# A change to a kernel

A Trainium2 kernel in raw Bass. Each change is traced through the code before it is run; then its result is given, and at the end why.

## The inputs

From the reference program:

~~~python
kernel_name = 'mk_vit_tower_cls_d1_tok_img768_r4_8ad60f'
~~~

The reference program's inputs, by name, type and shape:

~~~text
x: float32 [64, 3, 224, 224]
cls_tok: float32 [1, 1, 192]
L0_tok_W: float32 [192, 768]
L0_tok_b: float32 [192]
L0_attn_W_in: float32 [192, 768]
L0_attn_conv_w: float32 [4, 384, 384]
L0_attn_conv_b: float32 [384]
L0_attn_W_x: float32 [384, 32]
L0_attn_W_dt: float32 [384, 384]
L0_attn_b_dt: float32 [384]
L0_attn_A_log: float32 [384, 16]
L0_attn_D: float32 [384]
L0_attn_W_out: float32 [384, 192]
L0_attn_gamma: float32 [192]
L0_attn_beta: float32 [192]
L0_ffn_switch_w: float32 [192, 8]
L0_ffn_switch_b: float32 [8]
L0_ffn_w1: float32 [8, 192, 768]
L0_ffn_b1: float32 [8, 768]
L0_ffn_w2: float32 [8, 768, 192]
L0_ffn_b2: float32 [8, 192]
~~~

## The kernel

This version passes the check below. Parts that the changes do not touch are left out, as marked.

~~~python
from contextlib import ExitStack
import concourse.bass as bass
from concourse import mybir
F32 = mybir.dt.float32
I32 = mybir.dt.int32
BF16 = mybir.dt.bfloat16
U32 = mybir.dt.uint32
ALU = mybir.AluOpType
ACT = mybir.ActivationFunctionType
AX = mybir.AxisListType
ds = bass.ds
P = 128
IMAGES = 64
PAIRS = IMAGES // 2
PATCHES = 196
L = PATCHES + 1
TOK = IMAGES * L
N2 = 2 * L
H0 = 99
HSTEP = L - H0
DIM = 192
DLO = DIM - P
PD = 768
KP = PD // P
INNER = 384
MB = INNER // P
NS = 16
LEAD = 3
TAPS = 4
E = 8
FF = 768
KF = FF // P
CAP = int(1.25 * TOK / E)
COLS = 2 * IMAGES
TS = 256
TILES = TOK // TS + E
SLOTS = TILES * TS
GRING = 4
FULL = TILES // GRING * GRING
SC = SLOTS // P
NOBODY = 1 << 15
BISECT = 29
EPS = 1e-5
A_BUFS, B_BUFS = 4, 8
FOLDED = range(6)
SUMS = NS - len(FOLDED)
C_ON_POOL = (0, 2, 4, 6, 8, 10)
C_ON_DVE = tuple(s for s in range(NS) if s not in C_ON_POOL)
PIECES = (0, 2, 3)
POOL_SET = 8 + 2 * GRING
def need(eng, sem, count):
    if not isinstance(count, int) or count > 0:
        eng.wait_ge(sem, count)
def sums_until(s):
    return s + 1 - sum(1 for k in FOLDED if 2 * k <= s)
def build(nc, x, cls_tok, tok_w, tok_b, w_inx, w_zlo, w_zhi, conv_w, conv_b, w_x, w_dt, b_dt, a_log, d_skip, w_out, gamma,
          beta, sw_w, sw_b, w_pack, w1_hi, b2, out):
    rows_dram = nc.dram_tensor("rows_scratch", (TOK, 2 * DIM), F32, kind="Internal").ap()
    slot_dram = nc.dram_tensor("slot_scratch", (SLOTS, 1), I32, kind="Internal").ap()
    gate_dram = nc.dram_tensor("gate_scratch", (TOK, 2), F32, kind="Internal").ap()
    with ExitStack() as ctx:
        def sb(name, shape, dt=F32):
            return ctx.enter_context(nc.sbuf_tensor(name, shape, dt))
        def sem(name):
            return ctx.enter_context(nc.semaphore(name))
        ident = sb("ident", [P, P])
        wtok = sb("wtok", [P, KP, DIM])
        v_lo = sb("v_lo", [P, TAPS, INNER])
        v_hi = sb("v_hi", [P, 2, INNER])
        wz_lo = sb("wz_lo", [P, INNER])
        wz_hi = sb("wz_hi", [DLO, INNER])
        wx = sb("wx", [P, MB, 4, 2 * NS])
        pick = sb("pick", [P, 2 * NS, P], BF16)
# ... lines 74 to 88 left out
        at = [0]
        def carve(parts, *shape):
            n = 1
            for k in shape:
                n *= k
            v = arena[0:parts, at[0]:at[0] + n]
            at[0] += n + n % 2
            if len(shape) == 2:
                v = v.rearrange("p (a b) -> p a b", a=shape[0])
            elif len(shape) == 3:
                v = v.rearrange("p (a b c) -> p a b c", a=shape[0], b=shape[1])
            elif len(shape) == 4:
                v = v.rearrange("p (a b c d) -> p a b c d", a=shape[0], b=shape[1], c=shape[2])
            return v
# ... lines 103 to 130 left out
        at[0] = 0
# ... lines 132 to 149 left out
        before = carve(H0, H0)
# ... lines 151 to 157 left out
        lo_c, hi_c = carve(H0, E), carve(H0, E)
        gates = carve(H0, COLS, 2)
        tile_no = carve(1, TILES)
        tile_cmp = carve(1, TILES, E)
        tile_ex = carve(1, TILES).bitcast(I32)
        slot_id = carve(P, SC).bitcast(I32)
        sidx = [carve(H0, 8).bitcast(I32) for _ in range(2)]
        sval = [carve(H0, 8).bitcast(I32) for _ in range(2)]
        gidx = [carve(P, 2).bitcast(I32) for _ in range(GRING)]
        pidx = [carve(P, 2).bitcast(I32) for _ in range(2)]
        grow = [carve(P, 2, 2 * DIM) for _ in range(GRING)]
        ggate = [carve(P, 2, 2) for _ in range(GRING)]
        wp = [carve(P, FF + KF * DIM + KF) for _ in range(2)]
        w1h = [carve(DLO, FF) for _ in range(2)]
        b2r = [carve(P, DIM) for _ in range(2)]
        g_lo = [carve(P, TS) for _ in range(2)]
        g_hi = [carve(DLO, TS) for _ in range(2)]
        hid = [carve(P, KF, TS) for _ in range(2)]
        mo = [carve(P, 2, DIM) for _ in range(2)]
        mt = [carve(P, 2, DIM) for _ in range(2)]
        assert max(a_end, at[0]) <= 42400, (a_end, at[0])
        pb = [ctx.enter_context(nc.psum_tensor(f"bank{i}", [P, 512], F32)) for i in range(8)]
        ps_y = pb[0:3]
        ps_b, ps_c = pb[3:5]
        ps_k = pb[5:7]
        ps_t = pb[7]
        ps_g = pb[3:5]
        s_const = sem("consts_landed")
        s_taps = sem("raw_taps_landed")
        s_pool0 = sem("pool_consts_set")
        s_dve0 = sem("dve_consts_set")
        s_nega = sem("neg_a_ready")
        s_clsrow = sem("class_row_landed")
        s_pick = sem("pick_clear")
        s_vmm = sem("tap_product_done")
        s_vcopy = sem("tap_copied")
        s_patch = sem("patches_landed")
        s_tokmm = sem("tok_product_done")
        s_hres = sem("residual_copied")
        s_h = sem("h_ready")
# ... lines 198 to 255 left out
        s_ranked = sem("rank_products_done")
        s_tie = sem("ties_ready")
        s_cnt = sem("bisect_counts_ready")
        s_bis = sem("bisect_totals_ready")
        s_fill = sem("slots_cleared")
        s_desti = sem("slots_of_tokens_ready")
        s_dest = [sem(f"slot_batch_ready{i}") for i in range(2)]
        s_scat = [sem(f"slot_ids_scattered{i}") for i in range(2)]
        s_tex = sem("tile_experts_ready")
        s_slot = sem("slot_ids_landed")
        s_gate = sem("gates_ready")
        s_gated = sem("gates_stored")
        s_w = [sem(f"expert_weights_landed{i}") for i in range(2)]
        s_gidx0 = sem("first_gather_ids_ready")
        s_gidx = [sem(f"gather_ids_ready{i}") for i in range(GRING)]
        s_gat = [sem(f"rows_gathered{i}") for i in range(GRING)]
        s_mtr = sem("tile_transposed")
        s_mtc = sem("tile_transposes_copied")
        s_m1 = sem("hidden_product_done")
        s_hid = sem("hidden_ready")
        s_m2 = sem("expert_product_done")
        s_keepx = sem("kept_input_ready")
        s_mbias = sem("expert_bias_added")
        s_mo = [sem(f"tile_rows_ready{i}") for i in range(GRING)]
        s_put = [sem(f"tile_rows_stored{i}") for i in range(2)]
        CLEAR = 5
        CONSTS = 20
        BC, DT, Z = MB, MB + 1, 2 * MB + 1
        def bank(t):
            return ps_k[t - Z] if Z <= t < Z + 2 else ps_t
        def o_tile(c):
            return ps_k[c // 2][0:H0, (c % 2) * DIM:(c % 2 + 1) * DIM]
        def c_used(eng, n, s):
            if s in C_ON_POOL:
                need(eng, s_cc, len(C_ON_POOL) * n + C_ON_POOL.index(s) + 1)
            else:
                need(eng, s_mul, len(C_ON_DVE) * n + C_ON_DVE.index(s) + 1)
        def c_applied(eng, n, s):
            if s in C_ON_POOL:
                need(eng, s_mulp, len(C_ON_POOL) * n + C_ON_POOL.index(s) + 1)
            else:
                need(eng, s_mul, len(C_ON_DVE) * n + C_ON_DVE.index(s) + 1)
        block = ctx.enter_context(nc.Block())
        @block.sync
        def _(sp):
            for dst, src in (
                (wtok[:, :, :], tok_w), (wz_lo[:, :], w_zlo), (wz_hi[:, :], w_zhi), (wdt[:, :, :], w_dt),
                (wout[:, :, :], w_out), (cb[:, :], conv_b), (bdt[:, :], b_dt), (dsk[:, :], d_skip), (neg_a[:, :, :], a_log),
                (tok_bias[:, 0, :], tok_b.partition_broadcast(H0)), (tok_bias[:, 1, :], tok_b.partition_broadcast(H0)),
                (gam[:, :], gamma.partition_broadcast(H0)), (bet[:, :], beta.partition_broadcast(H0)),
                (sww_lo[:, :], sw_w[0:P, :]), (sww_hi[:, :], sw_w[P:DIM, :]), (swb[:, :], sw_b.partition_broadcast(H0)),
                *((wx[:, :, c, :], w_x) for c in range(4)),
            ):
                sp.dma_start(dst, src).then_inc(s_const, 16)
            sp.dma_start(raw_taps, conv_w).then_inc(s_taps, 16)
            sp.dma_start(raw_win, w_inx).then_inc(s_taps, 16)
            sp.wait_ge(s_const, 16 * CONSTS)
            sp.dma_start(tok_bias[0:1, 0, :], cls_tok).then_inc(s_clsrow, 16)
            def load_patches(n):
                need(sp, s_tokmm, 2 * n)
                sp.dma_start(patches[:, :, :, 1:L], x[ds(n, 1)].rearrange("o p k b n -> (o p) k b n")
                             if not isinstance(n, int) else x[n]).then_inc(s_patch, 16)
            def store_rows(n, r):
                sp.wait_ge(s_rows, n + 1)
                t = rows_dram[ds(n * N2, N2), :].rearrange("(b t) d -> t b d", b=2)
                v = rows[r].rearrange("p (b f) d -> p b f d", f=2)
                sp.dma_start(t[0:H0], v[:, :, 0, :]).then_inc(s_stored[r], 16)
                sp.dma_start(t[H0:L], v[1:H0, :, 1, :]).then_inc(s_stored[r], 16)
            def body(i, r, tok):
                if tok:
                    load_patches(i + 2)
                if not isinstance(i, int) or i >= 1:
                    store_rows(i - 1, 1 - r)
            sp.wait_ge(s_dve0, 1)
            load_patches(0)
            load_patches(1)
            for i in range(4):
                body(i, i % 2, True)
            with sp.Fori(4, PAIRS - 3, 2) as i:
                body(i, 0, True)
                body(i + 1, 1, True)
            body(PAIRS - 2, 0, False)
            body(PAIRS - 1, 1, False)
            store_rows(PAIRS - 1, 1)
            for b in range(2):
                sp.wait_ge(s_scat[b], 16 * COLS // 2)
            sp.wait_ge(s_fill, 16)
            sp.dma_start(slot_id, slot_dram.rearrange("(p c) o -> p (c o)", p=P)).then_inc(s_slot, 16)
            def load_expert(k, r):
                need(sp, s_m2, 2 * (k - 1))
                need(sp, s_mbias, k - 1)
                e = sp.value_load(tile_ex[0:1, ds(k, 1)], min_val=0, max_val=E - 1)
                sp.dma_start(wp[r], w_pack[ds(e, 1)].rearrange("o p n -> (o p) n")).then_inc(s_w[r], 16)
                sp.dma_start(w1h[r], w1_hi[ds(e, 1)].rearrange("o p n -> (o p) n")).then_inc(s_w[r], 16)
                sp.dma_start(b2r[r], b2[ds(e, 1), :].rearrange("o n -> (o n)").partition_broadcast(P)).then_inc(s_w[r], 16)
            sp.wait_ge(s_tex, 1)
            load_expert(0, 0)
            load_expert(1, 1)
            def gates_out():
                sp.wait_ge(s_gate, 1)
                g = gate_dram.rearrange("(b t) w -> t b w", t=L)
                v = gates.rearrange("p (b f) w -> p b f w", f=2)
                sp.dma_start(g[0:H0], v[:, :, 0, :]).then_inc(s_gated, 16)
                sp.dma_start(g[H0:L], v[1:H0, :, 1, :]).then_inc(s_gated, 16)
            gates_out()
            with sp.Fori(2, TILES - 2, 2) as k:
                load_expert(k, 0)
                load_expert(k + 1, 1)
            load_expert(TILES - 1, 0)
            for r in range(2):
                sp.wait_ge(s_stored[r], 16 * PAIRS)
                sp.wait_ge(s_put[r], 32 * ((TILES + 1 - r) // 2))
            sp.wait_ge(s_gated, 32)
        @block.gpsimd
        def _(pool):
            pool.memset(ident[:, :], 0.0).then_inc(s_pool0, 1)
            pool.memset(minus_half[:, :], -0.5).then_inc(s_pool0, 1)
            pool.wait_ge(s_pool0, 2)
            pool.affine_select(out=ident[:, :], in_=ident[:, :], compare_op=ALU.not_equal, fill=1.0, base=0,
                               pattern=[[-1, P]], channel_multiplier=1).then_inc(s_pool0, 1)
            def rstd(n, which):
                s_in, mv, rs, nb, s_out = ((s_ve1, mv1, rs1, nb1, s_rs1), (s_ve2, mv2, rs2, nb2, s_rs2),
                                           (s_ve3, mv3, rs3, nb3, s_rs3))[which - 1]
                pool.wait_ge(s_in, n + 1)
                pool.tensor_tensor(rs[:, :], mv[:, :, 1], minus_half[0:H0, :], ALU.pow).then_inc(s_pow[which - 1], 1)
                pool.wait_ge(s_pow[which - 1], n + 1)
                pool.tensor_tensor(nb[:, :], mv[:, :, 0], rs[:, :], ALU.mult).then_inc(s_out, 1)
            def times_c(n, s):
                x = C_ON_POOL.index(s)
                pool.wait_ge(s_scan, NS * n + s + 1)
                pool.wait_ge(s_cc, len(C_ON_POOL) * n + x + 1)
                v = hb[s % B_BUFS]
                pool.tensor_tensor(v[:, :, :], v[:, :, :], c_copy[x].unsqueeze(1).to_broadcast([P, MB, N2]),
                                   ALU.mult).then_inc(s_mulp, 1)
            def rest_bc(n, r):
                pool.wait_ge(s_gev, 10 * n + BC + 1)
                pool.tensor_tensor(bcf, bcf, bc3[r], ALU.subtract).then_inc(s_bcrest, 1)
            def fold(n, k):
                c_applied(pool, n, 2 * k)
                c_applied(pool, n, 2 * k + 1)
                a, b = hb[2 * k % B_BUFS], hb[(2 * k + 1) % B_BUFS]
                pool.tensor_tensor(b[:, :, :], a[:, :, :], b[:, :, :], ALU.add).then_inc(s_fold, 1)
            def apply_gamma(n, r):
                pool.wait_ge(s_onorm, n + 1)
                v = rows[r][:, :, 0:DIM]
                pool.tensor_tensor(v, v, gam[:, :].unsqueeze(1).to_broadcast([H0, 4, DIM]), ALU.mult).then_inc(s_gam, 1)
            def gate_y(n, r):
                pool.wait_ge(s_yev, MB * (n + 1))
                pool.wait_ge(s_z, n + 1)
                pool.tensor_tensor(y[:, :, :], y[:, :, :], xz[r][:, MB:2 * MB, :], ALU.mult).then_inc(s_ysz, 1)
            def add_beta(n):
                pool.wait_ge(s_hres, n + 1)
                pool.tensor_tensor(hres[:, :, :], hres[:, :, :], bet[:, :].unsqueeze(1).to_broadcast([H0, 4, DIM]),
                                   ALU.add).then_inc(s_hbeta, 1)
            def add_residual(n, r):
                pool.wait_ge(s_gam, n + 1)
                pool.wait_ge(s_hbeta, n + 1)
                pool.tensor_tensor(rows[r][:, :, 0:DIM], rows[r][:, :, 0:DIM], hres[:, :, :], ALU.add).then_inc(s_h2, 1)
            def softplus_rest(n, r):
                pool.wait_ge(s_spe, n + 1)
                pool.tensor_tensor(spv[:, :, :], spv[:, :, :], spe[:, :, :], ALU.add).then_inc(s_spd, 1)
                pool.wait_ge(s_spd, n + 1)
                pool.wait_ge(s_spt, n + 1)
                pool.tensor_tensor(spv[:, :, :], spv[:, :, :], delta[r][:, :, :], ALU.subtract).then_inc(s_spc, 1)
            def make_du(n, r):
                pool.wait_ge(s_delta, n + 1)
                need(pool, s_bx, NS * (n - 1))
                pool.tensor_tensor(du[r][:, :, :], delta[r][:, :, :], xz[r][:, 0:MB, :], ALU.mult).then_inc(s_du, 1)
# ... lines 424 to 496 left out
            def scatter(u, r):
                pool.wait_ge(s_fill, 16)
                pool.wait_ge(s_dest[r], u)
                for c in range(8):
                    pool.indirect_dma_start(
                        out=slot_dram, out_offset=bass.IndirectOffsetOnAxis(ap=sidx[r][:, c:c + 1].bitcast(U32), axis=0),
                        in_=sval[r][:, c:c + 1], in_offset=None, bounds_check=last_slot, oob_is_err=False,
                    ).then_inc(s_scat[r], 16)
# ... lines 505 to 507 left out
            def gather(g, u):
# ... lines 509 to 513 left out
                for f in range(2):
                    i = bass.IndirectOffsetOnAxis(ap=gidx[g][:, f:f + 1].bitcast(U32), axis=0)
                    pool.indirect_dma_start(out=grow[g][:, f, :], out_offset=None, in_=rows_dram, in_offset=i,
                                            bounds_check=last_token, oob_is_err=False).then_inc(s_gat[g], 16)
                    pool.indirect_dma_start(out=ggate[g][:, f, :], out_offset=None, in_=gate_dram, in_offset=i,
                                            bounds_check=last_token, oob_is_err=False).then_inc(s_gat[g], 16)
            def put(g, u):
                r = g % 2
                pool.wait_ge(s_gated, 32)
                pool.wait_ge(s_mo[g], u)
                for f in range(2):
                    pool.indirect_dma_start(
                        out=out, out_offset=bass.IndirectOffsetOnAxis(ap=pidx[r][:, f:f + 1].bitcast(U32), axis=0),
                        in_=mo[r][:, f, :], in_offset=None, bounds_check=last_token, oob_is_err=False,
                    ).then_inc(s_put[r], 16)
# ... lines 529 to 539 left out
        def _(act):
            act.wait_ge(s_const, 16 * CONSTS)
            act.activation(neg_a[:, :, :], neg_a[:, :, :], ACT.Exp).then_inc(s_nega, 1)
            act.wait_ge(s_nega, 1)
            act.activation(neg_a[:, :, :], neg_a[:, :, :], ACT.Copy, scale=-1.0).then_inc(s_nega, 1)
            def decays(n, r, s):
                b = s % A_BUFS
# ... lines 547 to 553 left out
            def copy_residual(n, r):
                need(act, s_h2, n)
                act.wait_ge(s_h, n + 1)
                act.activation(hres[:, :, :], h[r][:, :, :], ACT.Copy).then_inc(s_hres, 1)
            def normalise(n, dst, src, rs, nb, s_rs, s_out):
                act.wait_ge(s_rs, n + 1)
                for c in range(4):
                    ins = act.activation(dst(c), src(c), ACT.Identity, scale=rs[:, c:c + 1], bias=nb[:, c:c + 1])
                ins.then_inc(s_out, 1)
            def front_norm(n, r):
                need(act, s_trf, 2 * n)
                normalise(n, lambda c: hn[:, c, :], lambda c: h[r][:, c, :], rs1, nb1, s_rs1, s_hn)
            def out_norm(n, r):
                need(act, s_stored[r], 16 * (n - r))
                normalise(n, lambda c: rows[r][:, c, 0:DIM], o_tile, rs2, nb2, s_rs2, s_onorm)
            def row_norm(n, r):
                need(act, s_trb, 2 * (n - 1))
                normalise(n, lambda c: rows[r][:, c, DIM:2 * DIM], lambda c: rows[r][:, c, 0:DIM], rs3, nb3, s_rs3, s_rows)
            def copy_front_t(n, b):
                act.wait_ge(s_trf, 2 * n + b + 1)
                if b == 0:
                    need(act, s_gmm, 10 * n)
                act.activation(t_lo[:, b, 1:L + 1], ps_k[b][:, 0:L], ACT.Copy)
                act.activation(t_hi[0:DLO, b, 1:L + 1], ps_k[b][0:DLO, L:2 * L], ACT.Copy)
                act.activation(t_hi[DLO:P, b, 0:L], ps_k[b][0:DLO, L:2 * L], ACT.Copy).then_inc(s_trf_copied, 1)
            def copy_c(n, s):
                x = C_ON_POOL.index(s)
                act.wait_ge(s_cb, NS * n + s + 1)
                need(act, s_mulp, len(C_ON_POOL) * (n - 1) + x + 1)
                act.activation(c_copy[x], ps_c[:, 0:N2], ACT.Copy).then_inc(s_cc, 1)
            def copy_product(n, r, t):
                act.wait_ge(s_gmm, 10 * n + t + 1)
# ... lines 586 to 607 left out
            def middle_bc(n, r):
                act.wait_ge(s_bcrest, n + 1)
                act.activation(bc3[r][DLO:P], bcf[DLO:P], ACT.Copy).then_inc(s_bcmid, 1)
            def silu_x(n, r):
                act.wait_ge(s_gev, 10 * n + BC)
                act.activation(xz[r][:, 0:MB, :], xz[r][:, 0:MB, :], ACT.Silu).then_inc(s_x, 1)
            def silu_z(n, r):
                act.wait_ge(s_gev, 10 * (n + 1))
                act.activation(xz[r][:, MB:2 * MB, :], xz[r][:, MB:2 * MB, :], ACT.Silu).then_inc(s_z, 1)
            def softplus(n, r):
                act.wait_ge(s_gev, 10 * n + Z)
                act.activation(spe[:, :, :], spe[:, :, :], ACT.Exp, scale=-1.0).then_inc(s_spe, 1)
                act.wait_ge(s_spe, n + 1)
                need(act, s_bx, NS * (n - 1))
                act.activation(du[r][:, :, :], spe[:, :, :], ACT.Ln, bias=1.0).then_inc(s_spl, 1)
            def copy_back_t(n, b):
                act.wait_ge(s_trb, 2 * n + b + 1)
                if b == 0:
                    need(act, s_lgmm, n)
                act.activation(h2_lo[:, 2 * b:2 * b + 2, :], ps_t[:, 0:2 * H0], ACT.Copy)
                act.activation(h2_hi[:, 2 * b:2 * b + 2, :], ps_t[0:DLO, 2 * H0:4 * H0], ACT.Copy).then_inc(s_trb_copied, 1)
            def body(i, r, front, tokens):
                back = not isinstance(i, int) or i >= 1
# ... lines 631 to 681 left out
            for i in range(4):
                body(i, i % 2, True, True)
            with act.Fori(4, PAIRS - 3, 2) as i:
                body(i, 0, True, True)
                body(i + 1, 1, True, True)
            body(PAIRS - 2, 0, True, False)
            body(PAIRS - 1, 1, False, False)
            out_norm(PAIRS - 1, 1)
            row_norm(PAIRS - 1, 1)
            copy_back_t(PAIRS - 1, 0)
            copy_back_t(PAIRS - 1, 1)
            act.wait_ge(s_exin, 1)
            act.activation(ex, ex, ACT.Exp).then_inc(s_exout, 1)
            def batch(t, r):
                need(act, s_scat[r], 16 * 8 * ((t - r) // 2) if isinstance(t, int) else 64 * (t - r))
                act.activation(sidx[r], desti[:, ds(t * 8, 8)], ACT.Copy)
                act.activation(sval[r], ids[:, ds(t * 8, 8)], ACT.Copy).then_inc(s_dest[r], 1)
            act.wait_ge(s_desti, 1)
            batch(0, 0)
            batch(1, 1)
            with act.Fori(2, COLS // 8 - 1, 2) as t:
                batch(t, 0)
                batch(t + 1, 1)
            def tile_copies(k, r):
                act.wait_ge(s_mtr, k + 1)
                need(act, s_m1, KF * (k - 1))
                act.activation(g_lo[r], ps_t[:, 0:TS], ACT.Copy)
                act.activation(g_hi[r], ps_t[0:DLO, TS:2 * TS], ACT.Copy).then_inc(s_mtc, 1)
            def gelus(k, r):
                b1 = wp[r][:, FF + KF * DIM:]
                need(act, s_m2, 2 * (k - 1))
                for f in range(KF):
                    act.wait_ge(s_m1, KF * k + f + 1)
                    act.activation(hid[r][:, f, :], (ps_y + ps_g[0:1])[f % 4][:, 0:TS], ACT.Gelu,
                                   bias=b1[:, f:f + 1]).then_inc(s_hid, 1)
            tile_copies(0, 0)
            for k in range(2):
                gelus(k, k)
                tile_copies(k + 1, 1 - k)
            with act.Fori(2, TILES - 2, 2) as k:
                gelus(k, 0)
                tile_copies(k + 1, 1)
                gelus(k + 1, 1)
                tile_copies(k + 2, 0)
            gelus(TILES - 1, 0)
        @block.tensor
        def _(pe):
            pe.wait_ge(s_taps, 32)
            n = 0
            for k in range(TAPS):
                for lo, m in ((0, P), (P, DLO)):
                    need(pe, s_vcopy, n - 1)
                    for c in range(MB):
                        mm = pe.matmul(ps_g[n % 2][0:m, 0:INNER], raw_win[:, c, lo:lo + m], raw_taps[:, k, c, :],
                                       start=(c == 0), stop=(c == MB - 1))
                    mm.then_inc(s_vmm, 1)
                    n += 1
            VPROD = n
            def tok(n, b, first, last):
# ... lines 741 to 745 left out
                for a in range(first, last):
                    f, c = a // KP, a % KP
                    mm = pe.matmul(ps_k[b][0:H0, f * DIM:(f + 1) * DIM], patches[:, c, b, f * HSTEP:f * HSTEP + H0],
                                   wtok[:, c, :], start=(c == 0), stop=(c == KP - 1))
                if last == 2 * KP:
                    mm.then_inc(s_tokmm, 1)
            def front_t(n, b):
                if b == 0:
                    pe.wait_ge(s_hn, n + 1)
                need(pe, s_gev, 10 * (n - 1) + Z + 1 + b)
                for f in (1, 0):
                    c = f * HSTEP
                    pe.transpose(ps_k[b][:, c:c + H0], hn[:, 2 * b + f, 0:P], ident[0:H0, 0:H0])
                    mm = pe.transpose(ps_k[b][0:DLO, L + c:L + c + H0], hn[:, 2 * b + f, P:DIM], ident[0:H0, 0:H0])
                mm.then_inc(s_trf, 1)
            def product(n, r, t, first=0, last=6):
                o = bank(t)
# ... lines 763 to 795 left out
                if last == 6:
                    mm.then_inc(s_gmm, 1)
            def spread_b(n, r, s):
                if s == 0:
                    pe.wait_ge(s_bc3, n + 1)
                need(pe, s_bx, NS * n + s)
                pe.matmul(ps_b[:, 0:N2], pick[:, s, :], bc3[r], start=True, stop=True).then_inc(s_bb, 1)
            def spread_c(n, r, s):
                c_used(pe, n if s else n - 1, (s - 1) % NS)
                pe.matmul(ps_c[:, 0:N2], pick[:, NS + s, :], bc3[r], start=True, stop=True).then_inc(s_cb, 1)
            def state_sum(n, s):
# ... lines 807 to 812 left out
                for m in range(MB):
                    mm = pe.matmul(ps_y[m][:, 0:N2], ident[:, :], hb[s % B_BUFS][:, m, :], start=(sums_until(s) == 1),
                                   stop=(s == NS - 1))
                mm.then_inc(s_ysum, 1)
            def out_product(n, b):
                if b == 0:
# ... lines 819 to 824 left out
                for f in range(2):
                    c = b * L + f * HSTEP
                    for k in range(MB):
                        mm = pe.matmul(ps_k[b][0:H0, f * DIM:(f + 1) * DIM], y[:, k, c:c + H0], wout[:, k, :],
                                       start=(k == 0), stop=(k == MB - 1))
                mm.then_inc(s_opmm, 1)
            def back_t(n, r, b):
                if b == 0:
                    pe.wait_ge(s_rows, n + 1)
                    pe.wait_ge(s_gev, min(10 * (n + 2) + Z, 10 * PAIRS) if isinstance(n, int) else 10 * (n + 2) + Z)
                need(pe, s_trb_copied, 2 * n + b)
                for f in range(2):
                    src = rows[r][:, 2 * b + f, DIM:2 * DIM]
                    pe.transpose(ps_t[:, f * H0:(f + 1) * H0], src[:, 0:P], ident[0:H0, 0:H0])
                    mm = pe.transpose(ps_t[0:DLO, (2 + f) * H0:(3 + f) * H0], src[:, P:DIM], ident[0:H0, 0:H0])
                mm.then_inc(s_trb, 1)
            def router(n):
                pe.wait_ge(s_trb_copied, 2 * (n + 1))
                for c in range(4):
                    o = ps_t[0:H0, c * E:(c + 1) * E]
                    pe.matmul(o, h2_lo[:, c, :], sww_lo[:, :], start=True, stop=False)
                    mm = pe.matmul(o, h2_hi[:, c, :], sww_hi[:, :], start=False, stop=True)
                mm.then_inc(s_lgmm, 1)
            def body(i, r, front, tokens):
                back = not isinstance(i, int) or i >= 1
# ... lines 850 to 852 left out
                    def next_b():
                        if j + 2 < NS:
                            spread_b(i, r, j + 2)
                        elif front:
                            spread_b(n, o, j + 2 - NS)
# ... lines 858 to 918 left out
            router(n)
            def rank(src):
                for half in range(2):
                    v = src.rearrange("p e c -> p (e c)")[:, half * 512:(half + 1) * 512]
                    pe.matmul(ps_k[half][0:H0, :], before, v, start=True, stop=True)
                    mm = pe.matmul(ps_g[half][0:H0, :], every, v, start=True, stop=True)
                mm.then_inc(s_ranked, 1)
            pe.wait_ge(s_pool0, 3 + POOL_SET + 2)
            pe.wait_ge(s_lg, PAIRS)
            pe.wait_ge(s_ohr, 1)
            rank(oh)
            with pe.Fori(0, BISECT, 1) as t:
                pe.wait_ge(s_cnt, t + 1)
                pe.matmul(ps_y[0][0:H0, 0:E], every, cnt, start=True, stop=True).then_inc(s_bis, 1)
            pe.wait_ge(s_cnt, BISECT + 1)
            pe.matmul(ps_y[0][0:H0, 0:E], every, cnt, start=True, stop=True).then_inc(s_bis, 1)
            pe.wait_ge(s_tie, 1)
            rank(sel)
            def tile_t(k, g):
                pe.wait_ge(s_gat[g], 64 * ((k - g) // GRING + 1) if isinstance(k, int) else 64 // GRING * (k - g) + 64)
                need(pe, s_mtc, k)
                for f in range(2):
                    pe.transpose(ps_t[:, f * P:(f + 1) * P], grow[g][:, f, DIM:DIM + P], ident[:, :])
                    mm = pe.transpose(ps_t[0:DLO, TS + f * P:TS + (f + 1) * P], grow[g][:, f, DIM + P:2 * DIM], ident[:, :])
                mm.then_inc(s_mtr, 1)
            def hidden(k, r):
                pe.wait_ge(s_w[r], 48 * ((k - r) // 2 + 1) if isinstance(k, int) else 24 * (k - r) + 48)
                pe.wait_ge(s_mtc, k + 1)
                for f in range(KF):
                    o = (ps_y + ps_g[0:1])[f % 4][:, 0:TS]
                    need(pe, s_hid, KF * k + f - 3)
                    c = slice(f * P, (f + 1) * P)
                    pe.matmul(o, wp[r][:, c], g_lo[r], start=True, stop=False)
                    pe.matmul(o, w1h[r][:, c], g_hi[r], start=False, stop=True).then_inc(s_m1, 1)
            def expert_out(k, r):
                w2 = wp[r][:, FF:FF + KF * DIM].rearrange("p (f d) -> p f d", f=KF)
                need(pe, s_mbias, k)
                for f in range(2):
                    for c in range(KF):
                        if f == 0:
                            pe.wait_ge(s_hid, KF * k + c + 1)
                        mm = pe.matmul(ps_k[f][:, 0:DIM], hid[r][:, c, f * P:(f + 1) * P], w2[:, c, :], start=(c == 0),
                                       stop=(c == KF - 1))
                    mm.then_inc(s_m2, 1)
            pe.wait_ge(s_gate, 1)
            def ring(k, tiles=GRING):
                for g in range(tiles):
                    hidden(k + g, g % 2)
                    if g + 1 < tiles or tiles == GRING:
                        tile_t(k + g + 1, (g + 1) % GRING)
                    expert_out(k + g, g % 2)
            tile_t(0, 0)
            ring(0)
            with pe.Fori(GRING, FULL - GRING + 1, GRING) as k:
                ring(k)
            ring(FULL, TILES - FULL)
        @block.vector
        def _(dve):
            dve.memset(patches[:, :, :, 0:1], 0.0).then_inc(s_dve0, 1)
            dve.memset(t_lo[:, :, :], 0.0).then_inc(s_dve0, 1)
            dve.memset(t_hi[:, :, :], 0.0).then_inc(s_dve0, 1)
            for b in range(A_BUFS):
                ins = dve.memset(decay[b][:, :, :, 0:1], 0.0)
            ins.then_inc(s_dve0, 1)
            n = 0
            for k in range(TAPS):
                dve.wait_ge(s_vmm, n + 1)
                dve.tensor_copy(v_lo[:, k, :], ps_g[n % 2][:, 0:INNER]).then_inc(s_vcopy, 1)
                n += 1
                dve.wait_ge(s_vmm, n + 1)
                o = v_hi[0:DLO, k // 2, :] if k % 2 == 0 else v_hi[DLO:P, k // 2, :]
                dve.tensor_copy(o, ps_g[n % 2][0:DLO, 0:INNER]).then_inc(s_vcopy, 1)
                n += 1
            dve.wait_ge(s_const, 16 * CONSTS)
# ... lines 993 to 1002 left out
            def embed(n, r):
                need(dve, s_hres, n - 1)
                for b in range(2):
                    dve.wait_ge(s_tokmm, 2 * n + b + 1)
                    ins = dve.tensor_tensor(h[r][:, 2 * b:2 * b + 2, :], ps_k[b][0:H0, 0:2 * DIM].rearrange(
                        "p (f d) -> p f d", f=2), tok_bias[:, :, :], ALU.add)
                ins.then_inc(s_h, 1)
            def stats(n, src, st, mv, s_in, s_st, s_mv, s_ve):
                if s_in is not None:
                    dve.wait_ge(s_in, n + 1)
# ... lines 1013 to 1023 left out
            def front_stats(n, r):
                embed(n, r)
                stats(n, lambda c: h[r][:, c, :], st1, mv1, s_h, s_st1, s_mv1, s_ve1)
            def bx(n, r, s):
# ... lines 1028 to 1035 left out
                dve.tensor_tensor(hb[s % B_BUFS][:, :, :], du[r][:, :, :],
                                  ps_b[:, 0:N2].unsqueeze(1).to_broadcast([P, MB, N2]), ALU.mult).then_inc(s_bx, 1)
            def scan(n, s):
                b, a = s % B_BUFS, s % A_BUFS
                dve.wait_ge(s_a, NS * n + s + 1)
                dve.wait_ge(s_bx, NS * n + s + 1)
                v = hb[b].rearrange("p m t -> p (m t)")
                dve.tensor_tensor_scan(v, decay[a].rearrange("p m b t -> p (m b t)"), v, 0.0, ALU.mult,
                                       ALU.add).then_inc(s_scan, 1)
            def times_c(n, s):
                dve.wait_ge(s_scan, NS * n + s + 1)
                dve.wait_ge(s_cb, NS * n + s + 1)
                dve.tensor_tensor(hb[s % B_BUFS][:, :, :], hb[s % B_BUFS][:, :, :],
                                  ps_c[:, 0:N2].unsqueeze(1).to_broadcast([P, MB, N2]), ALU.mult).then_inc(s_mul, 1)
            def last_bc(n, r):
                v = slice(P - 2 * NS, P)
                dve.wait_ge(s_bcmid, n + 1)
                dve.tensor_tensor(bc3[r][v], bcf[v], bc3[r][v], ALU.subtract).then_inc(s_bc3, 1)
            def take_y(n, r, m):
                dve.wait_ge(s_ysum, SUMS * (n + 1))
                if m == 0:
                    need(dve, s_opmm, 2 * n)
                dve.scalar_tensor_tensor(out=y[:, m, :], in0=xz[r][:, m, :], scalar=dsk[:, m:m + 1],
                                         in1=ps_y[m][:, 0:N2], op0=ALU.mult, op1=ALU.add).then_inc(s_yev, 1)
            def out_stats(n):
                dve.wait_ge(s_opmm, 2 * (n + 1))
                stats(n, o_tile, st2, mv2, None, s_st2, s_mv2, s_ve2)
            def row_stats(n, r):
                stats(n, lambda c: rows[r][:, c, 0:DIM], st3, mv3, s_h2, s_st3, s_mv3, s_ve3)
            def take_logits(n):
                dve.wait_ge(s_lgmm, n + 1)
                dve.tensor_tensor(logits[:, ds(4 * n, 4), :], ps_t[0:H0, 0:4 * E].rearrange("p (c e) -> p c e", c=4),
                                  swb[:, :].unsqueeze(1).to_broadcast([H0, 4, E]), ALU.add).then_inc(s_lg, 1)
            def softplus_t(n, r):
                dve.wait_ge(s_spe, n + 1)
                need(dve, s_a, NS * (n - 1))
                dve.tensor_scalar(delta[r][:, :, :], spe[:, :, :], 1.0, -1.0, ALU.add, ALU.add).then_inc(s_spt, 1)
            def make_delta(n, r):
                dve.wait_ge(s_spl, n + 1)
                dve.wait_ge(s_spc, n + 1)
                dve.tensor_tensor(delta[r][:, :, :], spv[:, :, :], du[r][:, :, :], ALU.add).then_inc(s_delta, 1)
# ... lines 1077 to 1126 left out
            def link(ins):
                steps[0] += 1
                ins.then_inc(s_d, 1)
                dve.wait_ge(s_d, steps[0])
            def by_column(v):
                return v.unsqueeze(1).to_broadcast([H0, E, COLS])
            def by_expert(v):
                return v.unsqueeze(2).to_broadcast([H0, E, COLS])
            def last(v):
                return v.unsqueeze(2).to_broadcast([H0, COLS, E])
# ... lines 1137 to 1203 left out
            PER = 5
            def halve(t):
                c = [base + PER * t]
                def chain(ins):
                    c[0] = c[0] + 1
                    ins.then_inc(s_d, 1)
                    dve.wait_ge(s_d, c[0])
# ... lines 1211 to 1240 left out
            def gather_ids(k, g):
                if isinstance(k, int) and k < GRING:
                    done = s_gidx0
                else:
                    done = s_gidx[g]
                    dve.wait_ge(s_mtr, k - GRING + 1)
                dve.tensor_copy(gidx[g], slot_id[:, ds(2 * k, 2)]).then_inc(done, 1)
            def kept_input(k, g, r):
                dve.wait_ge(s_gat[g], 64 * ((k - g) // GRING + 1) if isinstance(k, int) else 64 // GRING * (k - g) + 64)
                for f in range(2):
                    ins = dve.scalar_tensor_tensor(out=mt[r][:, f, :], in0=grow[g][:, f, DIM:2 * DIM],
                                                   scalar=ggate[g][:, f, 1:2], in1=grow[g][:, f, 0:DIM], op0=ALU.mult,
                                                   op1=ALU.add)
                ins.then_inc(s_keepx, 1)
            def finish(k, g, r):
                need(dve, s_put[r], 32 * ((k - r) // 2) if isinstance(k, int) else 16 * (k - r))
                dve.tensor_copy(pidx[r], gidx[g])
                dve.wait_ge(s_w[r], 48 * ((k - r) // 2 + 1) if isinstance(k, int) else 24 * (k - r) + 48)
                for f in range(2):
                    dve.wait_ge(s_m2, 2 * k + f + 1)
                    ins = dve.tensor_tensor(mo[r][:, f, :], ps_k[f][:, 0:DIM], b2r[r], ALU.add)
                ins.then_inc(s_mbias, 1)
                dve.wait_ge(s_mbias, k + 1)
                dve.wait_ge(s_keepx, k + 1)
                for f in range(2):
                    ins = dve.scalar_tensor_tensor(out=mo[r][:, f, :], in0=mo[r][:, f, :], scalar=ggate[g][:, f, 0:1],
                                                   in1=mt[r][:, f, :], op0=ALU.mult, op1=ALU.add)
                ins.then_inc(s_mo[g], 1)
            dve.wait_ge(s_slot, 16)
            for g in range(GRING):
                gather_ids(g, g)
            def tile(k, g, more):
                kept_input(k, g, g % 2)
                finish(k, g, g % 2)
                if more:
                    gather_ids(k + GRING, g)
            for g in range(GRING):
                tile(g, g, True)
            with dve.Fori(GRING, FULL - 2 * GRING + 1, GRING) as k:
                for g in range(GRING):
                    tile(k + g, g, True)
            for t in range(FULL - GRING, TILES):
                tile(t, t % GRING, t + GRING < TILES)
def kernel(x, cls_tok, L0_tok_W, L0_tok_b, L0_attn_W_in, L0_attn_conv_w, L0_attn_conv_b, L0_attn_W_x, L0_attn_W_dt,
           L0_attn_b_dt, L0_attn_A_log, L0_attn_D, L0_attn_W_out, L0_attn_gamma, L0_attn_beta, L0_ffn_switch_w,
           L0_ffn_switch_b, L0_ffn_w1, L0_ffn_b1, L0_ffn_w2, L0_ffn_b2):
    import numpy as np
    import concourse.bacc as bacc
    from concourse.bass_utils import run_bass_kernel_spmd
    a = np.asarray
    def blocks(w, k):
        return a(w).reshape(k, P, -1).transpose(1, 0, 2)
    def column(v, k):
        return a(v).reshape(k, P).T
    w_in = a(L0_attn_W_in)
    w1, w2 = a(L0_ffn_w1), a(L0_ffn_w2)
    w_pack = np.concatenate([
        w1[:, 0:P, :],
        w2.reshape(E, KF, P, DIM).transpose(0, 2, 1, 3).reshape(E, P, KF * DIM),
        a(L0_ffn_b1).reshape(E, KF, P).transpose(0, 2, 1),
    ], axis=2)
    side = 14
    xt = a(x).reshape(PAIRS, 2, 3, side, 16, side, 16).transpose(0, 2, 4, 6, 1, 3, 5)
    xt = xt.reshape(PAIRS, KP, P, 2, PATCHES).transpose(0, 2, 1, 3, 4)
    arrays = {
        "x": xt,
        "cls_tok": a(cls_tok).reshape(1, DIM),
        "tok_w": blocks(a(L0_tok_W).T, KP),
        "tok_b": a(L0_tok_b),
        "w_inx": blocks(w_in[:, 0:INNER].T, MB),
        "w_zlo": w_in[0:P, INNER:],
        "w_zhi": w_in[P:DIM, INNER:],
        "conv_w": a(L0_attn_conv_w).reshape(TAPS, MB, P, INNER).transpose(2, 0, 1, 3),
        "conv_b": column(L0_attn_conv_b, MB),
        "w_x": blocks(L0_attn_W_x, MB),
        "w_dt": blocks(L0_attn_W_dt, MB),
        "b_dt": column(L0_attn_b_dt, MB),
        "a_log": blocks(L0_attn_A_log, MB),
        "d_skip": column(L0_attn_D, MB),
        "w_out": blocks(L0_attn_W_out, MB),
        "gamma": a(L0_attn_gamma),
        "beta": a(L0_attn_beta),
        "sw_w": a(L0_ffn_switch_w),
        "sw_b": a(L0_ffn_switch_b),
        "w_pack": w_pack,
        "w1_hi": w1[:, P:DIM, :],
        "b2": a(L0_ffn_b2),
    }
    arrays = {f"in_{k}": np.ascontiguousarray(v) for k, v in arrays.items()}
    nc = bacc.Bacc("TRN2", target_bir_lowering=False, num_devices=1)
    args = [nc.dram_tensor(k, v.shape, F32, kind="ExternalInput").ap() for k, v in arrays.items()]
    out = nc.dram_tensor("out_tokens", (TOK, DIM), F32, kind="ExternalOutput").ap()
    build(nc, *args, out)
    r = run_bass_kernel_spmd(nc, [arrays], core_ids=[0])
    return r.results[0]["out_tokens"].reshape(IMAGES, L, DIM)
~~~

## The check

Each version is built for the chip and then run in the instruction-level simulator with its race detector on. The run must end, and the outputs must be finite and agree with the reference within bounds. A version can fail by a data race, a semaphore race, a deadlock, NaN or inf, wrong values, a read of memory that it has not written, or a refusal by the build. The simulator fills memory that was never written with NaN and refuses most reads of bytes that still belong to an earlier tile. The race detector takes semaphore waits and drains, with what follows from them, as order. Queue order serves between TensorE's matmuls and transposes, except in the row-tile case below; on another engine it does not order a compute instruction's write after an earlier compute instruction's read, whatever the distance. It also counts as data races, when nothing orders them, two engines on one PSUM bank and 32-partition quadrant, reads included; two matmuls from different row tiles of one tiling mode into one bank and quadrant; and two Pool instructions in which different Q7 cores both read or both write the same 16 partitions, the cores being counted from each operand's start partition. A wait on an engine's compute instruction covers its earlier compute instructions. Most reads of SBUF or PSUM bytes last written under another tensor's name are refused, padding included.

## Change 1, to the kernel above

~~~diff
--- before.py
+++ after.py
@@ -48,13 +48,15 @@
 C_ON_DVE = tuple(s for s in range(NS) if s not in C_ON_POOL)
 PIECES = (0, 2, 3)
 POOL_SET = 8 + 2 * GRING
+W_HI = FF + FF // 2
+W_DOWN = KF * DIM
 def need(eng, sem, count):
     if not isinstance(count, int) or count > 0:
         eng.wait_ge(sem, count)
 def sums_until(s):
     return s + 1 - sum(1 for k in FOLDED if 2 * k <= s)
 def build(nc, x, cls_tok, tok_w, tok_b, w_inx, w_zlo, w_zhi, conv_w, conv_b, w_x, w_dt, b_dt, a_log, d_skip, w_out, gamma,
-          beta, sw_w, sw_b, w_pack, w1_hi, b2, out):
+          beta, sw_w, sw_b, w_pack, b2, out):
     rows_dram = nc.dram_tensor("rows_scratch", (TOK, 2 * DIM), F32, kind="Internal").ap()
     slot_dram = nc.dram_tensor("slot_scratch", (SLOTS, 1), I32, kind="Internal").ap()
     gate_dram = nc.dram_tensor("gate_scratch", (TOK, 2), F32, kind="Internal").ap()
@@ -167,11 +169,9 @@
         pidx = [carve(P, 2).bitcast(I32) for _ in range(2)]
         grow = [carve(P, 2, 2 * DIM) for _ in range(GRING)]
         ggate = [carve(P, 2, 2) for _ in range(GRING)]
-        wp = [carve(P, FF + KF * DIM + KF) for _ in range(2)]
-        w1h = [carve(DLO, FF) for _ in range(2)]
-        b2r = [carve(P, DIM) for _ in range(2)]
-        g_lo = [carve(P, TS) for _ in range(2)]
-        g_hi = [carve(DLO, TS) for _ in range(2)]
+        wp = [carve(P, W_HI + W_DOWN + KF) for _ in range(GRING)]
+        b2r = [carve(P, DIM) for _ in range(GRING)]
+        g_t = [carve(P, 2, TS) for _ in range(2)]
         hid = [carve(P, KF, TS) for _ in range(2)]
         mo = [carve(P, 2, DIM) for _ in range(2)]
         mt = [carve(P, 2, DIM) for _ in range(2)]
@@ -182,6 +182,9 @@
         ps_k = pb[5:7]
         ps_t = pb[7]
         ps_g = pb[3:5]
+        ps_hid = (pb[0:2], pb[2:4])
+        ps_last = pb[4:6]
+        ps_out = pb[6]
         s_const = sem("consts_landed")
         s_taps = sem("raw_taps_landed")
         s_pool0 = sem("pool_consts_set")
@@ -265,7 +268,7 @@
         s_slot = sem("slot_ids_landed")
         s_gate = sem("gates_ready")
         s_gated = sem("gates_stored")
-        s_w = [sem(f"expert_weights_landed{i}") for i in range(2)]
+        s_w = [sem(f"expert_weights_landed{i}") for i in range(GRING)]
         s_gidx0 = sem("first_gather_ids_ready")
         s_gidx = [sem(f"gather_ids_ready{i}") for i in range(GRING)]
         s_gat = [sem(f"rows_gathered{i}") for i in range(GRING)]
@@ -295,6 +298,11 @@
                 need(eng, s_mulp, len(C_ON_POOL) * n + C_ON_POOL.index(s) + 1)
             else:
                 need(eng, s_mul, len(C_ON_DVE) * n + C_ON_DVE.index(s) + 1)
+        def hidden_part(g, f):
+            r = g % 2
+            if f < 4:
+                return ps_hid[r][f % 2][:, f // 2 * TS:(f // 2 + 1) * TS]
+            return ps_last[f - 4][:, r * TS:(r + 1) * TS]
         block = ctx.enter_context(nc.Block())
         @block.sync
         def _(sp):
@@ -341,16 +349,15 @@
                 sp.wait_ge(s_scat[b], 16 * COLS // 2)
             sp.wait_ge(s_fill, 16)
             sp.dma_start(slot_id, slot_dram.rearrange("(p c) o -> p (c o)", p=P)).then_inc(s_slot, 16)
-            def load_expert(k, r):
-                need(sp, s_m2, 2 * (k - 1))
-                need(sp, s_mbias, k - 1)
+            def load_expert(k, g):
+                need(sp, s_m2, k - GRING + 1)
+                need(sp, s_mbias, k - GRING + 1)
                 e = sp.value_load(tile_ex[0:1, ds(k, 1)], min_val=0, max_val=E - 1)
-                sp.dma_start(wp[r], w_pack[ds(e, 1)].rearrange("o p n -> (o p) n")).then_inc(s_w[r], 16)
-                sp.dma_start(w1h[r], w1_hi[ds(e, 1)].rearrange("o p n -> (o p) n")).then_inc(s_w[r], 16)
-                sp.dma_start(b2r[r], b2[ds(e, 1), :].rearrange("o n -> (o n)").partition_broadcast(P)).then_inc(s_w[r], 16)
+                sp.dma_start(wp[g], w_pack[ds(e, 1)].rearrange("o p n -> (o p) n")).then_inc(s_w[g], 16)
+                sp.dma_start(b2r[g], b2[ds(e, 1), :].rearrange("o n -> (o n)").partition_broadcast(P)).then_inc(s_w[g], 16)
             sp.wait_ge(s_tex, 1)
-            load_expert(0, 0)
-            load_expert(1, 1)
+            for g in range(GRING):
+                load_expert(g, g)
             def gates_out():
                 sp.wait_ge(s_gate, 1)
                 g = gate_dram.rearrange("(b t) w -> t b w", t=L)
@@ -358,10 +365,11 @@
                 sp.dma_start(g[0:H0], v[:, :, 0, :]).then_inc(s_gated, 16)
                 sp.dma_start(g[H0:L], v[1:H0, :, 1, :]).then_inc(s_gated, 16)
             gates_out()
-            with sp.Fori(2, TILES - 2, 2) as k:
-                load_expert(k, 0)
-                load_expert(k + 1, 1)
-            load_expert(TILES - 1, 0)
+            with sp.Fori(GRING, FULL - GRING + 1, GRING) as k:
+                for g in range(GRING):
+                    load_expert(k + g, g)
+            for k in range(FULL, TILES):
+                load_expert(k, k % GRING)
             for r in range(2):
                 sp.wait_ge(s_stored[r], 16 * PAIRS)
                 sp.wait_ge(s_put[r], 32 * ((TILES + 1 - r) // 2))
@@ -702,28 +710,33 @@
             with act.Fori(2, COLS // 8 - 1, 2) as t:
                 batch(t, 0)
                 batch(t + 1, 1)
-            def tile_copies(k, r):
+            def tile_copies(k, g):
                 act.wait_ge(s_mtr, k + 1)
-                need(act, s_m1, KF * (k - 1))
-                act.activation(g_lo[r], ps_t[:, 0:TS], ACT.Copy)
-                act.activation(g_hi[r], ps_t[0:DLO, TS:2 * TS], ACT.Copy).then_inc(s_mtc, 1)
-            def gelus(k, r):
-                b1 = wp[r][:, FF + KF * DIM:]
-                need(act, s_m2, 2 * (k - 1))
+                need(act, s_m1, k - 1)
+                act.activation(g_t[g % 2][:, 0, :], ps_t[:, 0:TS], ACT.Copy)
+                act.activation(g_t[g % 2][0:DLO, 1, :], ps_t[0:DLO, TS:2 * TS], ACT.Copy)
+                act.activation(g_t[g % 2][DLO:P, 1, :], ps_t[0:DLO, TS:2 * TS], ACT.Copy).then_inc(s_mtc, 1)
+            def gelus(k, g):
+                b1 = wp[g][:, W_HI + W_DOWN:]
+                act.wait_ge(s_m1, k + 1)
+                need(act, s_m2, k - 1)
                 for f in range(KF):
-                    act.wait_ge(s_m1, KF * k + f + 1)
-                    act.activation(hid[r][:, f, :], (ps_y + ps_g[0:1])[f % 4][:, 0:TS], ACT.Gelu,
-                                   bias=b1[:, f:f + 1]).then_inc(s_hid, 1)
+                    act.activation(hid[g % 2][:, f, :], hidden_part(g, f), ACT.Gelu, bias=b1[:, f:f + 1]).then_inc(s_hid, 1)
+            def turn(k, g, copies=True, hidden=True):
+                if copies:
+                    tile_copies(k + 2, (g + 2) % GRING)
+                if hidden:
+                    gelus(k + 1, (g + 1) % GRING)
             tile_copies(0, 0)
-            for k in range(2):
-                gelus(k, k)
-                tile_copies(k + 1, 1 - k)
-            with act.Fori(2, TILES - 2, 2) as k:
-                gelus(k, 0)
-                tile_copies(k + 1, 1)
-                gelus(k + 1, 1)
-                tile_copies(k + 2, 0)
-            gelus(TILES - 1, 0)
+            tile_copies(1, 1)
+            gelus(0, 0)
+            for k in range(GRING):
+                turn(k, k)
+            with act.Fori(GRING, FULL - GRING, GRING) as k:
+                for g in range(GRING):
+                    turn(k + g, g)
+            for k in range(FULL - GRING, TILES):
+                turn(k, k % GRING, k + 2 < TILES, k + 1 < TILES)
         @block.tensor
         def _(pe):
             pe.wait_ge(s_taps, 32)
@@ -941,37 +954,49 @@
                     pe.transpose(ps_t[:, f * P:(f + 1) * P], grow[g][:, f, DIM:DIM + P], ident[:, :])
                     mm = pe.transpose(ps_t[0:DLO, TS + f * P:TS + (f + 1) * P], grow[g][:, f, DIM + P:2 * DIM], ident[:, :])
                 mm.then_inc(s_mtr, 1)
-            def hidden(k, r):
-                pe.wait_ge(s_w[r], 48 * ((k - r) // 2 + 1) if isinstance(k, int) else 24 * (k - r) + 48)
+            def hidden(k, g):
+                pe.wait_ge(s_w[g], 32 * ((k - g) // GRING + 1) if isinstance(k, int) else 32 // GRING * (k - g) + 32)
                 pe.wait_ge(s_mtc, k + 1)
+                need(pe, s_hid, KF * (k - 1))
+                x = g_t[g % 2]
                 for f in range(KF):
-                    o = (ps_y + ps_g[0:1])[f % 4][:, 0:TS]
-                    need(pe, s_hid, KF * k + f - 3)
-                    c = slice(f * P, (f + 1) * P)
-                    pe.matmul(o, wp[r][:, c], g_lo[r], start=True, stop=False)
-                    pe.matmul(o, w1h[r][:, c], g_hi[r], start=False, stop=True).then_inc(s_m1, 1)
-            def expert_out(k, r):
-                w2 = wp[r][:, FF:FF + KF * DIM].rearrange("p (f d) -> p f d", f=KF)
+                    if f == 4:
+                        need(pe, s_hid, KF * k)
+                    pe.matmul(hidden_part(g, f), wp[g][:, f * P:(f + 1) * P], x[:, 0, :], start=(f not in (2, 3)),
+                              stop=False, skip_group_check=True)
+                for f in range(KF):
+                    v = slice((f % 2) * DLO, (f % 2 + 1) * DLO)
+                    c = FF + f // 2 * P
+                    mm = pe.matmul(hidden_part(g, f), wp[g][v, c:c + P], x[v, 1, :], start=False, stop=True,
+                                   skip_group_check=True)
+                mm.then_inc(s_m1, 1)
+            def expert_out(k, g):
+                w2 = wp[g][:, W_HI:W_HI + W_DOWN].rearrange("p (f d) -> p f d", f=KF)
                 need(pe, s_mbias, k)
                 for f in range(2):
                     for c in range(KF):
                         if f == 0:
                             pe.wait_ge(s_hid, KF * k + c + 1)
-                        mm = pe.matmul(ps_k[f][:, 0:DIM], hid[r][:, c, f * P:(f + 1) * P], w2[:, c, :], start=(c == 0),
-                                       stop=(c == KF - 1))
-                    mm.then_inc(s_m2, 1)
+                        mm = pe.matmul(ps_out[:, f * DIM:(f + 1) * DIM], hid[g % 2][:, c, f * P:(f + 1) * P], w2[:, c, :],
+                                       start=(c == 0), stop=(c == KF - 1))
+                mm.then_inc(s_m2, 1)
             pe.wait_ge(s_gate, 1)
-            def ring(k, tiles=GRING):
-                for g in range(tiles):
-                    hidden(k + g, g % 2)
-                    if g + 1 < tiles or tiles == GRING:
-                        tile_t(k + g + 1, (g + 1) % GRING)
-                    expert_out(k + g, g % 2)
+            def turn(k, g, nxt=True, after=True):
+                if nxt:
+                    hidden(k + 1, (g + 1) % GRING)
+                if after:
+                    tile_t(k + 2, (g + 2) % GRING)
+                expert_out(k, g)
             tile_t(0, 0)
-            ring(0)
-            with pe.Fori(GRING, FULL - GRING + 1, GRING) as k:
-                ring(k)
-            ring(FULL, TILES - FULL)
+            hidden(0, 0)
+            tile_t(1, 1)
+            for k in range(GRING):
+                turn(k, k)
+            with pe.Fori(GRING, FULL - GRING, GRING) as k:
+                for g in range(GRING):
+                    turn(k + g, g)
+            for k in range(FULL - GRING, TILES):
+                turn(k, k % GRING, k + 1 < TILES, k + 2 < TILES)
         @block.vector
         def _(dve):
             dve.memset(patches[:, :, :, 0:1], 0.0).then_inc(s_dve0, 1)
@@ -1255,11 +1280,10 @@
             def finish(k, g, r):
                 need(dve, s_put[r], 32 * ((k - r) // 2) if isinstance(k, int) else 16 * (k - r))
                 dve.tensor_copy(pidx[r], gidx[g])
-                dve.wait_ge(s_w[r], 48 * ((k - r) // 2 + 1) if isinstance(k, int) else 24 * (k - r) + 48)
-                for f in range(2):
-                    dve.wait_ge(s_m2, 2 * k + f + 1)
-                    ins = dve.tensor_tensor(mo[r][:, f, :], ps_k[f][:, 0:DIM], b2r[r], ALU.add)
-                ins.then_inc(s_mbias, 1)
+                dve.wait_ge(s_w[g], 32 * ((k - g) // GRING + 1) if isinstance(k, int) else 32 // GRING * (k - g) + 32)
+                dve.wait_ge(s_m2, k + 1)
+                dve.tensor_tensor(mo[r], ps_out[:, 0:2 * DIM].rearrange("p (f d) -> p f d", f=2),
+                                  b2r[g].unsqueeze(1).to_broadcast([P, 2, DIM]), ALU.add).then_inc(s_mbias, 1)
                 dve.wait_ge(s_mbias, k + 1)
                 dve.wait_ge(s_keepx, k + 1)
                 for f in range(2):
@@ -1296,6 +1320,7 @@
     w1, w2 = a(L0_ffn_w1), a(L0_ffn_w2)
     w_pack = np.concatenate([
         w1[:, 0:P, :],
+        w1[:, P:DIM].reshape(E, DLO, KF // 2, 2, P).transpose(0, 3, 1, 2, 4).reshape(E, P, FF // 2),
         w2.reshape(E, KF, P, DIM).transpose(0, 2, 1, 3).reshape(E, P, KF * DIM),
         a(L0_ffn_b1).reshape(E, KF, P).transpose(0, 2, 1),
     ], axis=2)
@@ -1323,7 +1348,6 @@
         "sw_w": a(L0_ffn_switch_w),
         "sw_b": a(L0_ffn_switch_b),
         "w_pack": w_pack,
-        "w1_hi": w1[:, P:DIM, :],
         "b2": a(L0_ffn_b2),
     }
     arrays = {f"in_{k}": np.ascontiguousarray(v) for k, v in arrays.items()}
~~~

### Trace

**Step 1, the diff in order.**
- Constants: `W_HI` = 768+384 = 1152, `W_DOWN` = 1152; `w1_hi` leaves `build`.
- Arena: `wp` becomes 4 × 2310 floats, `b2r` 4 × 192, `g_t` 2 × [P,2,256]; `w1h`, `g_lo`, `g_hi` go.
- PSUM: `ps_hid` banks 0-1 and 2-3, `ps_last` 4-5, `ps_out` 6; `ps_t` stays 7. `hidden_part` maps f to half banks.
- `s_w` has four members, 32 per tile.
- SP: `load_expert` is four deep, with new loops.
- ACT: `tile_copies` makes three copies, `gelus` one `s_m1` wait, order by `turn`.
- PE: `hidden` in two passes with 64-row operands, `expert_out` into one bank with one `s_m2` per tile, order by `turn`.
- DVE: `finish` does one add from `ps_out`.
- Host: `w_pack` holds the high rows of w1 folded.

**Step 2, space.** Old FFN pieces: 2·1926 + 2·768 + 2·192 + 4·256 = 6796 floats. New: 4·2310 + 4·192 + 2·512 = 11032. Growth is 4236 floats, 16944 bytes. Sizes: TOK = 12608, TILES = 57, FULL = 56, SC = 114. The printed carves from `lo_c` on then sum to about 19730 of 42400. The carves on the left-out lines cannot be summed, so the assert stays a residual risk, with some 22600 floats for them.

**Step 3, packing.** `w1[:, P:DIM].reshape(E, 64, 3, 2, 128)` splits hidden column f·128+p into (f//2, f%2, p). The transpose gives (E, 2, 64, 3, 128), so row (f%2)·64+d, column (f//2)·128+p. `hidden` reads `wp[g][v, c:c + P]` with v = (f%2)·64 and c = 768+(f//2)·128. These agree. w2 begins at 1152 and b1 at 2304, both as sliced. The moving operand `x[v, 1, :]` needs the high input on both halves; the second and third activations write partitions 0-63 and 64-127 from `ps_t[0:DLO]`, the same form as `t_hi[DLO:P...]` in `copy_front_t`. Both matmul operands start at the same partition, 0 or 64.

**Step 4, row tiles.** Do row tiles 0 and 64 meet in one bank? For r=0: f=0,2 go to bank 0 with rows 0; f=1,3 to bank 1 with rows 64; f=4 to bank 4 with rows 0; f=5 to bank 5 with rows 64. For r=1 banks 2, 3 take the same parity, and 4, 5 keep theirs. Within `hidden`, no bank gets two row tiles of the 64-row mode. The first pass is 128 rows, another mode, and queue order serves there. The increment sits on f=5; the Trainium skill (TensorE) states that concurrent matmuls complete in program order, so it covers f=4. Closed.

**Step 5, accumulate flags.** f=0 starts and clears bank 0's bits over all 512 columns; f=2 goes to columns 256-511 with `start=False`, finds clear bits and overwrites. f=1 and f=3 act likewise. f=4 and f=5 start in their own banks, clearing bits of the other tile's half. Is that half still accumulating? Tile k-1 finished both passes earlier on the queue, and only bits are cleared (PSUM page of the Trainium skill). The second pass finds all its bits set and adds. In `expert_out`, f=1's start clears bits of f=0's finished half; nothing adds there afterwards. Closed.

**Step 6, bank conflicts.** `hidden(k)` waits `s_hid` ≥ 6(k-1): gelus(k-2) have left its pair. Before f=4 it waits ≥ 6k: gelus(k-1) have left banks 4-5. With k=1, f=0..3 fill banks 2-3 while ACT reads 0-1 and 4-5; f=4 waits 6. With k=2 the waits are 6 and 12. `gelus(k)` waits `s_m1` ≥ k+1, after the whole of `hidden(k)`. Bank 6: `expert_out(k)` waits `s_mbias` ≥ k, and DVE waits `s_m2` ≥ k+1. Bank 7: `tile_t(k)` waits `s_mtc` ≥ k, and the copies wait `s_mtr` ≥ k+1. Earlier users of banks 0 and 3-6 are the rank and bisect sums; `hidden(0)` follows `s_gate` and a gather, whose slots derive from those sums. Their readers are partly left out.

**Step 7, SBUF reuse.** `g_t[k%2]`: `tile_copies(k)` waits `s_m1` ≥ k-1, so hidden(k-2) is done. `hid`: `gelus(k)` waits `s_m2` ≥ k-1, so expert_out(k-2) is done. `wp[g]`: `load_expert(k)` waits `s_m2` ≥ k-3, so expert_out(k-4) is done; that one waited for all six gelus of its tile, covering the b1 reads. `b2r[g]`: `s_mbias` ≥ k-3. Loads 0-3 skip their waits and write fresh slots after `s_tex`. Could the longer `wp` cover phase-one bytes still read, such as `rows` under its last stores? Where `rows` lies, and the Pool waits on `s_stored`, are left out; compute readers of that phase precede the routing that `s_tex` ends. This stays open, with no printed line showing a fault.

**Step 8, weight counts.** Two DMAs give 32. For tile 4, slot 0: 32·(4//4+1) = 64; symbolic 8·(4-0)+32 = 64. Tile 5, slot 1: 8·4+32 = 64. Last, tile 56: 32·15 = 480. The next load of a slot follows both consumers, PE and DVE, through `s_m2` and `s_mbias`, so no other increment can fill a wait.

**Step 9, progress.** PE: tile_t(0), hidden(0), tile_t(1), then hidden(k+1), tile_t(k+2), expert_out(k). ACT: copies 0, copies 1, gelus 0, then copies k+2, gelus k+1.
- Start: copies 0 frees hidden(0) and tile_t(1); copies 1 needs `s_mtr` 2; gelus(0) needs `s_m1` 1.
- Turn 0: hidden(1) stops at f=4 for `s_hid` 6, given by gelus(0), which waits nothing later. tile_t(2) lets copies 2 run.
- Turn 1: hidden(2) needs `s_mtc` 3 and 12 gelus, both from ACT turn 0. gelus(2) needs `s_m2` 1, from PE turn 0.
- Middle, k=20: tile_t(22) needs gather ids issued after finish(18), which needs expert_out(18), two turns earlier. hidden(21) needs the load that waits `s_m2` 18.

The Pool interleaving of gathers and puts is left out; a put of tile k-1 ahead of that gather would still progress.

**Step 10, ends.** PE and ACT: python 0-3, `Fori(4, 52, 4)` covers 4-51, then 52-56. Turn 55 issues hidden(56) and no transpose; turn 56 only expert_out. ACT's last gelus is 56. SP: 0-3, then 4-55, then 56. DVE covers 0-56 unchanged. All counts reach 57 tiles.

**Step 11, DVE add.** `mo[r]` [P,2,192] takes `ps_out[:, 0:384]` as [P,2,192] and `b2r[g]` broadcast over dim 1: one PSUM input and one SBUF input, starting at partition 0. The `s_put` wait protects `mo[r]`, and `s_mbias` ≥ k+1 precedes the second use. The remaining printed users of `s_m1`, `s_m2`, `s_w` were all converted.

**Step 12, weighing.** No printed line yields a fault. The riskiest new access is f=4 in `ps_last`, sharing its bank with the previous tile's half; `need(pe, s_hid, KF * k)` closes it. The shared `ps_hid` banks are closed by the f%2 split. What remains is arena space and overlap on lines left out. The forecast is a pass.

Verdict before the run: it passes the check (chance of passing: 83 in 100).

### Result

The version passed the check. It also gave the right result on a Trainium2 chip.

## Why change 1 passed

A near version failed with a data race:

~~~text
PsumBankConflict: PSUM bank conflict (core 0): PE WRITE(bank0) and the earlier PE WRITE(bank0) both use PSUM bank 0, partitions 0-31, and nothing orders them: the earlier instruction is PE instruction #5129 and engine PE is only synchronized with PE instructions through #5122. PSUM collision: two Tensor Engine matmuls from different row tiles (stationary operands at SBUF partitions 0 and 64, tiling mode 64x128) write the same PSUM bank quadrant (partitions 0-127 and 0-127) without ordering. The PE array runs different row tiles of one tiling mode concurrently; on trn2 this is NRT error 1004 (PSUM_COLLISION) at 4 or more fp32 columns per matmul and silently wrong sums at 1-2 columns.
[cut]
~~~

From that version to this one (the hunks that bear on the fault; one other is left out):

~~~diff
--- before.py
+++ after.py
@@ -183,5 +183,6 @@
         ps_t = pb[7]
         ps_g = pb[3:5]
-        ps_hid = (pb[0:3], pb[3:6])
+        ps_hid = (pb[0:2], pb[2:4])
+        ps_last = pb[4:6]
         ps_out = pb[6]
         s_const = sem("consts_landed")
@@ -298,4 +299,9 @@
             else:
                 need(eng, s_mul, len(C_ON_DVE) * n + C_ON_DVE.index(s) + 1)
+        def hidden_part(g, f):
+            r = g % 2
+            if f < 4:
+                return ps_hid[r][f % 2][:, f // 2 * TS:(f // 2 + 1) * TS]
+            return ps_last[f - 4][:, r * TS:(r + 1) * TS]
         block = ctx.enter_context(nc.Block())
         @block.sync
@@ -955,13 +960,14 @@
                 need(pe, s_hid, KF * (k - 1))
                 x = g_t[g % 2]
-                def to(f):
-                    return ps_hid[g % 2][f % 3][:, f // 3 * TS:(f // 3 + 1) * TS]
                 for f in range(KF):
-                    pe.matmul(to(f), wp[g][:, f * P:(f + 1) * P], x[:, 0, :], start=(f < 3), stop=False,
-                              skip_group_check=True)
+                    if f == 4:
+                        need(pe, s_hid, KF * k)
+                    pe.matmul(hidden_part(g, f), wp[g][:, f * P:(f + 1) * P], x[:, 0, :], start=(f not in (2, 3)),
+                              stop=False, skip_group_check=True)
                 for f in range(KF):
                     v = slice((f % 2) * DLO, (f % 2 + 1) * DLO)
                     c = FF + f // 2 * P
-                    mm = pe.matmul(to(f), wp[g][v, c:c + P], x[v, 1, :], start=False, stop=True, skip_group_check=True)
+                    mm = pe.matmul(hidden_part(g, f), wp[g][v, c:c + P], x[v, 1, :], start=False, stop=True,
+                                   skip_group_check=True)
                 mm.then_inc(s_m1, 1)
             def expert_out(k, g):
~~~

The riskiest place is the second pass of `hidden`. There `v = slice((f % 2) * DLO, (f % 2 + 1) * DLO)` puts even f on SBUF partitions 0-63 and odd f on 64-127, two row tiles of one mode. The message and the PSUM page of the Trainium skill give the rule: such matmuls run concurrently and must not write one bank quadrant without ordering, and queue order does not serve.

`return ps_hid[r][f % 2][:, f // 2 * TS:(f // 2 + 1) * TS]` ties the bank to the same parity: f=0,2 share one bank and f=1,3 the other. `ps_last[f - 4]` gives f=4 and f=5 a bank each, with tiles of both r keeping the same row tile there.

The near version used `ps_hid[g % 2][f % 3]` over `pb[0:3]`. Bank 0 then took f=0 (stationary rows from 0) and f=3 (rows from 64). The message reports exactly bank 0, stationary operands at partitions 0 and 64, tiling mode 64x128. The pair is those second-pass matmuls: no other printed matmul into bank 0 has a 64-row stationary operand. The message numbers only the earlier of the two, #5129.

The new layout shares banks 4-5 between neighbouring tiles, so `need(pe, s_hid, KF * k)` must hold PE until the gelus of tile k-1 have read their halves. A run without that wait: not run.

The trace in hindsight. The forecast was right. Step 4 decided it: it listed the bank and row tile of each f for both r and found that within `hidden` no bank receives two row tiles of the 64-row mode, the very fault of the near version. Step 6 rightly closed the shared banks 4-5 with the `s_hid` waits of 6 and 12 for k=2. Recounted: growth 4236 floats, printed carves 19730, tile 56 waits 480, `Fori(4, 52, 4)` covers 4-51. The pass settles the doubts left open for the check: the arena assert in step 2, the overlap with phase-one buffers in step 7, the readers of the earlier sums in step 6 and the Pool order in step 9. Those four rested on left-out lines.

To carry over. When a matmul is split into 64-row halves packed at partitions 0 and 64, list for every output its row tile and its PSUM bank, and check that no bank quadrant gets both row tiles without a wait. Where neighbouring tiles share a bank, also find the wait that keeps PE out until the other engine has read its half.
